# A change to a kernel

A Trainium2 kernel in raw Bass. Each change is traced through the code before it is run; then its result is given, and at the end why.

## The inputs

From the reference program:

~~~python
kernel_name = 'mk_early_fusion_d1_tok_img768_r4_a693d9'
~~~

The reference program's inputs, by name, type and shape:

~~~text
x: float32 [64, 12, 224, 224]
txt: float32 [64, 32, 192]
L0_tok_channel_weights: float32 [12, 192]
L0_attn_norm_scale: float32 [192]
L0_attn_norm_bias: float32 [192]
L0_attn_W_attn: float32 [192, 576]
L0_attn_b_attn: float32 [576]
L0_attn_W_proj: float32 [192, 192]
L0_attn_b_proj: float32 [192]
L0_attn_sinks: float32 [12]
L0_attn_rezero: float32 [1]
L0_ffn_gate_w: float32 [8, 192]
L0_ffn_w13: float32 [8, 1024, 192]
L0_ffn_w2: float32 [8, 192, 512]
L0_ffn_norm_w: float32 [8, 192]
~~~

## The kernel

This version passes the check below. Parts that the changes do not touch are left out, as marked.

~~~python
import math
from contextlib import ExitStack
import numpy as np
import concourse.bass as bass
from concourse import mybir
IMG, PATCH, CH = 224, 16, 12
SIDE = IMG // PATCH
HALF = PATCH // 2
GRP = 4
NG = CH // GRP
XP = GRP * SIDE * 2
XF = HALF * IMG
D = 192
# ... lines 14 to 17 left out
TT = T // 2
IMG1 = SIDE * SIDE - TT
C = D // 2
C1 = C + 1
E, TOPK, HID = 8, 2, 512
# ... lines 23 to 27 left out
SUB = 4
ROWS = TT * SUB
def capacity(tokens):
    return int(math.ceil(1.25 * TOPK * tokens / E))
def constants(tokens):
# ... lines 33 to 57 left out
    for par in range(2):
        for s in range(2):
            filler[:, par, s, COL_ID] = tokens + (par * T + 2 * q + s) % ROWS
# ... lines 61 to 77 left out
    def __init__(self, half, par, lag=0):
        self.par = (par - lag) % 2
# ... lines 80 to 83 left out
def wait(eng, sem, value):
    if not (isinstance(value, int) and value <= 0):
        eng.wait_ge(sem, value)
# ... lines 87 to 90 left out
def build(nc, x, txt, chan_w, norm_scale, norm_bias, w_attn, b_attn, w_proj, b_proj, sinks,
# ... lines 92 to 100 left out
    TILES = CAP // ROWS
    assert FILLS * T == CAP and TILES * ROWS == CAP and TILES % 2 == 0 and B % 2 == 0
    assert CAP % (2 * T) == 0
    moe_rows = nc.dram_tensor("moe_rows", [SLOTS + 2 * ROWS, RW], fp32).ap()
    ctx = ExitStack()
    with ctx:
        def sb(name, shape, dt=fp32):
            return ctx.enter_context(nc.sbuf_tensor(name, shape, dt))
        def sem(name):
            return ctx.enter_context(nc.semaphore(name))
        bank = [ctx.enter_context(nc.psum_tensor(f"bank{i}", [128, 512], fp32)) for i in range(8)]
        cos = sb("cos", [TT, 2, 8])
        sin = sb("sin", [TT, 2, 16])
        ident = sb("ident", [128, 128])
        ident_r = sb("ident_r", [128, 128], fp32r)
        mask_q0 = sb("mask_q0", [TT, 4, TT], fp32r)
        mask_k = sb("mask_k", [TT, 4, TT], fp32r)
        sel = sb("sel", [128, HEADS, TT + 1], fp32r)
        split = sb("split", [128, 4])
        small = sb("small", [128, 2 * E + 2])
        minus_half = sb("minus_half", [TT, 4])
        before = sb("before", [TT, TT], bf16)
        ones = sb("ones", [TT, TT], bf16)
        patch = sb("patch", [XP, SIDE])
        filler = sb("filler", [TT, 2, 2, RW], u32)
        chan = sb("chan", [XP, NG, D])
# ... lines 127 to 134 stand in the diff
        sink_key = sb("sink_key", [128, HEADS])
        sink_hi = sb("sink_hi", [128, HEADS], fp32r)
        sink_ones = sb("sink_ones", [128, HEADS])
        gate = sb("gate", [C, 2, E])
        arena = sb("arena", [128, 2 * NG * XF])
        xin = [arena[0:XP, NG * XF * i:NG * XF * (i + 1)].rearrange("p (g f) -> p g f", g=NG) for i in range(2)]
        pooled = [sb(f"pooled{i}", [XP, NG, SIDE]) for i in range(2)]
        spread = sb("spread", [XP, NG, SIDE * SIDE])
        h = [sb(f"h{i}", [TT, 2, D]) for i in range(2)]
        h_keep = [sb(f"h_keep{i}", [TT, 2, D]) for i in range(2)]
        st1 = sb("st1", [TT, 2, 6])
        mv1 = sb("mv1", [TT, 2, 2])
        rstd1 = sb("rstd1", [TT, 2])
        minus_mean1 = sb("minus_mean1", [TT, 2])
        shifted1 = sb("shifted1", [TT, 2])
        var1 = sb("var1", [TT, 2])
        xn = sb("xn", [TT, 2, 2, C1])
# ... lines 152 to 157 stand in the diff
        pieces = sb("pieces", [128, 16 * HID + 4 * ROWS], fp32r)
        QF, KF = HEADS * T, PAIRS * 2 * (TT + 1)
        assert 2 * (QF + KF) <= 16 * HID + 4 * ROWS
        q_t = [pieces[:, QF * i:QF * (i + 1)].rearrange("p (a n) -> p a n", a=HEADS) for i in range(2)]
        k_t = [pieces[:, 2 * QF + KF * i:2 * QF + KF * (i + 1)].rearrange("p (a t n) -> p a t n", a=PAIRS, t=2)
               for i in range(2)]
        top = sb("top", [TT, 2, HEADS])
        shift = sb("shift", [TT, 2, 128])
        shift_hi = sb("shift_hi", [128, T], fp32r)
        shift_t = sb("shift_t", [128, T], fp32r)
        prob = sb("prob", [128, HEADS * T])
        staging, start = {}, 0
        for name, rows, width in (("mask_q0", TT, 4 * TT), ("mask_k", TT, 4 * TT), ("sel", 128, HEADS * (TT + 1)),
                                  ("before", TT, TT), ("sink_col", 128, HEADS)):
# ... lines 172 to 177 left out
        yn = sb("yn", [TT, 2, 2, C1])
        yn_t = sb("yn_t", [C1, 2, T])
# ... lines 180 to 187 left out
        xf_t = sb("xf_t", [C, 2, T])
# ... lines 189 to 205 left out
        taken = 0
        def view(parts, a, b):
            nonlocal taken
            taken += a * b
            assert taken <= 2 * NG * XF
            return arena[0:parts, taken - a * b:taken].rearrange("p (a b) -> p a b", a=a)
        w_raw = view(128, 2, 2 * HID)
        xr = [view(TT, SUB, RW) for _ in range(2)]
        z = view(TT, SUB, 256)
        act_g = view(128, 2, ROWS)
        hid = view(128, 4, ROWS)
        xw = view(TT, SUB, D)
        ys = [view(TT, SUB, D) for _ in range(2)]
        nw = sb("nw", [128, 2])
# ... lines 220 to 225 stand in the diff
        rms2 = sb("rms2", [TT, SUB])
        za_hi, za_lo, zb_hi, zb = (pieces[:, 16 * HID + ROWS * i:16 * HID + ROWS * (i + 1)] for i in range(4))
        w_slot = [sb(f"w_slot{i}", [TT, SUB]) for i in range(2)]
        who = [sb(f"who{i}", [TT, SUB], u32) for i in range(2)]
        loaded = sem("loaded")
        cleared = sem("cleared")
        prepared = sem("prepared")
        fold_done = sem("fold_done")
        folded = sem("folded")
        bias_placed = sem("bias_placed")
        held = sem("held")
        step0 = sem("step0")
        x_loaded = [sem(f"x_loaded{i}") for i in range(2)]
        txt_loaded = [sem(f"txt_loaded{i}") for i in range(2)]
# ... lines 240 to 271 left out
        ln2_step, ln2_done = sem("ln2_step"), sem("ln2_done")
        xf_turned, xf_ready = sem("xf_turned"), sem("xf_ready")
        gated, ranked, gaps_made, gate_exp = (sem(n) for n in ("gated", "ranked", "gaps_made", "gate_exp"))
        indexed = sem("indexed")
        hots_summed, ranks_made = sem("hots_summed"), sem("ranks_made")
        route_step = sem("route_step")
        weights_made, row_whole, ranks_read = sem("weights_made"), sem("row_whole"), sem("ranks_read")
        seen_counted = sem("seen_counted")
        routed = sem("routed")
        w_loaded = sem("w_loaded")
        w_rounded = sem("w_rounded")
        w_split = sem("w_split")
        rows_loaded = [sem(f"rows_loaded{i}") for i in range(2)]
        squared, rms_sum, rms_made, z_scaled, z_made = (sem(n) for n in ("squared", "rms_sum", "rms_made", "z_scaled", "z_made"))
# ... lines 286 to 296 stand in the diff
            for dst, src in (
                (cos[:, :, :], const["cos"]), (sin[:, :, :], const["sin"]), (ident[:, :], const["ident"]),
                (split[:, :], const["split"]), (small[:, :], const["small"]),
                (patch[:, :], const["patch"]), (filler[:, :, :, :], const["filler"]),
# ... lines 301 to 307 stand in the diff
            ):
                with nc.allow_non_contiguous_dma(reason="columns of a few vectors"):
                    sp.dma_start(dst, src).then_inc(loaded, 16)
            for g in range(NG):
                sp.dma_start(chan[:, g, :], chan_w[GRP * g:GRP * (g + 1), :].unsqueeze(1)
                             .to_broadcast([GRP, SIDE * 2, D])).then_inc(loaded, 16)
            for name in ("mask_q0", "mask_k", "sel", "before"):
                src = const[name]
                if len(src.shape) == 3:
                    src = src.rearrange("p a b -> p (a b)")
                sp.dma_start(staging[name], src).then_inc(loaded, 16)
            sp.wait_ge(cleared, 1)
            sp.dma_start(w_out[0:C, :, :], w_proj.rearrange("(c p) n -> p c n", p=C)).then_inc(loaded, 16)
            sp.dma_start(w_out[C:C1, 1, :], b_proj.rearrange("(a n) -> a n", a=1)).then_inc(loaded, 16)
            for r in range(2):
                sp.dma_start(sink_key[2 * HEADS + r:2 * HEADS + r + 1, :],
                             sinks.rearrange("(a n) -> a n", a=1)).then_inc(loaded, 16)
            sp.wait_ge(loaded, 16 * N_SMALL)
            sp.dma_start(out[TOKENS:TOKENS + ROWS, :].rearrange("(p s) n -> p s n", s=SUB),
                         filler[:, 0, 0, 0:D].bitcast(fp32).unsqueeze(1).to_broadcast([TT, SUB, D])
                         ).then_inc(spare_set, 16)
            sp.dma_start(moe_rows[SLOTS:SLOTS + 2 * ROWS, :].rearrange("(a p s) n -> p a (s n)", p=TT, s=2),
# ... lines 330 to 336 stand in the diff
        def load_image(sp, at):
            wait(sp, x_pooled, NG * (at.b - 1))
            sp.dma_start(xin[at.par][:, :, :], x_img[at.b, :, :, :]).then_inc(x_loaded[at.par], 16)
        def load_text(sp, at):
            wait(sp, ln1_done, at.b - 1)
            wait(sp, h_kept, at.b - 1)
            sp.dma_start(h[at.par][IMG1:TT, 1, :], txt[at.b, :, :]).then_inc(txt_loaded[at.par], 16)
        def fill_slots(sp, at):
            wait(sp, filled[at.par], 16 * at.half)
            sp.dma_start(rows_e[at.b, :, :, :],
                         filler[:, at.par, :, :].bitcast(fp32).rearrange("p s n -> p (s n)")
                         .unsqueeze(1).to_broadcast([TT, E, 2 * RW])).then_inc(filled[at.par], 16)
        def store_h2(sp, at):
            sp.wait_ge(h2_made, at.b + 1)
            sp.dma_start(out_b[at.b, :, :, :], h2[at.par][:, :, :]).then_inc(h2_stored[at.par], 16)
        def setup_vector(dve):
# ... lines 353 to 360 left out
            for tile in (w_qkv[C:C1, :, :], pieces[:, 0:2 * QF].bitcast(fp32), k_t[0][:, :, :, TT:TT + 1].bitcast(fp32), k_t[1][:, :, :, TT:TT + 1].bitcast(fp32),
# ... lines 362 to 366 left out
            for tile in (xn[:, :, :, C:C1], yn[:, :, :, C:C1], shift[:, :, 2 * HEADS:2 * HEADS + 2],
# ... lines 368 to 376 left out
            nc.vector.tensor_scalar(sink_tok[:, :], sink_tok[:, :], 4.0, None, ALU.mult)
            done(nc.vector.tensor_scalar(sink_ones[:, :], sink_key[:, :], 4.0, None, ALU.mult))
# ... lines 379 to 382 left out
            done(nc.vector.scalar_tensor_tensor(out=sink_ones[:, :], in0=sink_hi[:, :].bitcast(fp32), scalar=split[:, 3:4],
                                                in1=sink_ones[:, :], op0=ALU.mult, op1=ALU.add))
# ... lines 385 to 389 left out
            done(nc.vector.tensor_tensor(sink_at, sink_ones[:, :], sink_col, ALU.add))
            dve.wait_ge(fold_done, 1)
            nc.vector.tensor_tensor(b_fold[:, 0:288], bank[0][0:1, 0:288], b_row[:, 0:288], ALU.add)
            nc.vector.tensor_tensor(b_fold[:, 288:576], bank[1][0:1, 0:288], b_row[:, 288:576],
                                    ALU.add).then_inc(folded, 1)
            for c in range(2):
                nc.vector.tensor_scalar(w_qkv[0:C, c, :], w_qkv[0:C, c, :], scale_col[:, c:c + 1], None, ALU.mult)
            nc.vector.tensor_scalar(w_out[:, :, :], w_out[:, :, :], rez[:, 0:1], None,
                                    ALU.mult).then_inc(prepared, 1)
            dve.wait_ge(prepared, 1)
            dve.wait_ge(step0, n)
        def setup_tensor(pe):
            pe.wait_ge(loaded, 16 * N_SMALL)
            for half in range(2):
                for c in range(2):
                    last = nc.tensor.matmul(bank[half][0:1, 0:288], bias_col[:, c:c + 1],
                                            w_qkv[0:C, c, 288 * half:288 * (half + 1)],
# ... lines 407 to 409 left out
            pe.wait_ge(bias_placed, 16)
# ... lines 411 to 414 left out
        def pool_image(dve, at, g):
# ... lines 416 to 418 left out
            ins = nc.vector.tensor_reduce(
                pooled[at.par][:, g, :],
                xin[at.par][:, g, 0:XF // 2].rearrange("p (r j c) -> p j r c", r=HALF // 2, c=PATCH), AX.XY, ALU.add)
# ... lines 422 to 424 left out
        def row_stats(dve, at, src, norm):
# ... lines 426 to 435 left out
            nc.vector.tensor_scalar(minus_mean[:, :], mv[:, :, 0:1].rearrange("p a b -> p (a b)"), -1.0, None, ALU.mult)
            nc.vector.tensor_scalar(var[:, :], mv[:, :, 1:2].rearrange("p a b -> p (a b)"), LN_EPS, None,
                                    ALU.add).then_inc(step, 1)
# ... lines 439 to 442 left out
        def rotate(dve, at, t):
# ... lines 444 to 447 left out
            nc.vector.tensor_tensor(rot_c[:, t, :].rearrange("p (a k) -> p a k", k=8), src.rearrange("p (a k) -> p a k", k=8),
                                    cos[:, t, :].unsqueeze(1).to_broadcast([TT, 48, 8]), ALU.mult)
            nc.vector.tensor_tensor(rot_s[:, t, :].rearrange("p (a k) -> p a k", k=16), src.rearrange("p (a k) -> p a k", k=16),
                                    sin[:, t, :].unsqueeze(1).to_broadcast([TT, 24, 16]), ALU.mult).then_inc(qk_read[t], 1)
        def split_qk(dve, at, r):
# ... lines 453 to 457 left out
            if k < 3:
                for side in range(2):
                    lo = slice(64 * side, 64 * side + 64)
                    dst = q_t[at.par][lo, :, :].rearrange("p (a s) n -> p a s n", s=2)[:, 2 * k:2 * k + 2, side, :]
                    ins = nc.vector.scalar_tensor_tensor(
                        out=dst, in0=hi[lo, :].bitcast(fp32).rearrange("p (a n) -> p a n", a=2), scalar=split[lo, 0:1],
                        in1=src[lo, 0:4 * TT].rearrange("p (a n) -> p a n", a=2), op0=ALU.mult, op1=ALU.add)
            else:
                kk = k - 3
                dst = k_t[at.par][:, 2 * kk:2 * kk + 2, :, 0:TT].rearrange("p a t n -> p (a t) n")
                ins = nc.vector.scalar_tensor_tensor(
                    out=dst, in0=hi[:, :].bitcast(fp32).rearrange("p (a n) -> p a n", a=4), scalar=split[:, 1:2],
                    in1=src[:, 0:4 * TT].rearrange("p (a n) -> p a n", a=4), op0=ALU.mult, op1=ALU.add)
# ... lines 471 to 482 left out
        def make_shift(dve, at):
# ... lines 484 to 486 left out
            for part in range(2):
                ins = nc.vector.tensor_tensor(shift[:, :, HEADS * part:HEADS * (part + 1)], top[:, :, :],
                                              sink_tok[:, :].unsqueeze(1).to_broadcast([TT, 2, HEADS]), ALU.max)
            ins.then_inc(shift_made, 1)
        def split_shift(dve, at):
            dve.wait_ge(shift_rounded, at.b + 1)
            wait(dve, scored_t[8], at.b)
            nc.vector.scalar_tensor_tensor(out=shift_t[:, :], in0=shift_hi[:, :].bitcast(fp32), scalar=split[:, 2:3],
                                           in1=bank[7][:, 0:T], op0=ALU.mult, op1=ALU.add).then_inc(shift_ready, 1)
        def normalize(dve, at, t):
# ... lines 497 to 503 left out
            for c in range(2):
                ins = nc.vector.tensor_tensor(yn[:, t, c, 0:C].rearrange("p (a k) -> p a k", k=HD), src[:, 6 * c:6 * c + 6, 0:HD],
                                              rden[:, t, 6 * c:6 * c + 6].unsqueeze(2).to_broadcast([TT, 6, HD]), ALU.mult)
            ins.then_inc(y_normed, 1)
        def residual(dve, at):
# ... lines 509 to 513 left out
            nc.vector.tensor_tensor(h2[at.par][:, :, :], bank[5][0:TT, 0:2 * D].rearrange("p (t n) -> p t n", t=2),
                                    h_keep[at.par][:, :, :], ALU.add).then_inc(h2_made, 1)
# ... lines 516 to 518 left out
        def choose(dve, at):
# ... lines 520 to 528 left out
            nc.vector.tensor_tensor(gap[:, :], best[:, :, 1:2].rearrange("p a b -> p (a b)"),
                                    best[:, :, 0:1].rearrange("p a b -> p (a b)"), ALU.subtract).then_inc(gaps_made, 1)
# ... lines 531 to 539 left out
            nc.vector.tensor_tensor(hot_sum[:, :, :], hot[:, :, 0, :], hot[:, :, 1, :], ALU.add).then_inc(hots_summed, 1)
        def weigh(dve, at):
            n = at.b + 1
            dve.wait_ge(gate_exp, n)
            nc.vector.tensor_scalar(gden[:, :], gexp[:, :], 1.0, None, ALU.add).then_inc(route_step, 1)
# ... lines 545 to 547 left out
            nc.vector.tensor_tensor(gw[:, :, 1:2].rearrange("p a b -> p (a b)"), gexp[:, :],
                                    gw[:, :, 0:1].rearrange("p a b -> p (a b)"), ALU.mult).then_inc(weights_made, 1)
            dve.wait_ge(weights_made, n)
            nc.vector.tensor_tensor(wpick[:, :, :, :].rearrange("p t k e -> p (t k) e"), hot[:, :, :, :].rearrange("p t k e -> p (t k) e"),
                                    gw[:, :, :].rearrange("p t k -> p (t k)").unsqueeze(2).to_broadcast([TT, 4, E]),
                                    ALU.mult).then_inc(route_step, 1)
            dve.wait_ge(route_step, 8 * at.b + 5)
            nc.vector.tensor_tensor(row[at.par][:, :, COL_W:COL_W + E], wpick[:, :, 0, :], wpick[:, :, 1, :], ALU.add)
# ... lines 556 to 558 left out
            nc.vector.tensor_scalar(token[:, :], token[:, :], float(T), None, ALU.add)
        def assign(dve, at):
# ... lines 561 to 563 left out
            nc.vector.tensor_scalar(over[:, :, :], ranks, float(CAP), float(FAR), ALU.is_ge, ALU.mult)
            nc.vector.tensor_tensor(place[:, :, :], ranks, small[0:TT, 0:E].unsqueeze(1).to_broadcast([TT, 2, E]),
                                    ALU.add).then_inc(route_step, 1)
            dve.wait_ge(route_step, 8 * at.b + 6)
            nc.vector.tensor_tensor(place[:, :, :], place[:, :, :], over[:, :, :], ALU.add).then_inc(ranks_read, 1)
            dve.wait_ge(ranks_read, n)
            for k in range(2):
                ins = nc.vector.tensor_tensor(pick[:, :, k, :], hot[:, :, k, :], place[:, :, :], ALU.mult)
            ins.then_inc(route_step, 1)
            dve.wait_ge(route_step, 8 * at.b + 7)
            nc.vector.tensor_reduce(slot_f[:, :], pick[:, :, :, :].rearrange("p t k e -> p (t k) e"), AX.X,
                                    ALU.add).then_inc(route_step, 1)
            dve.wait_ge(route_step, 8 * at.b + 8)
            nc.vector.tensor_copy(slot[at.par][:, :], slot_f[:, :]).then_inc(routed, 1)
            nc.vector.tensor_tensor(seen[:, :], seen[:, :], hot_sum[:, 0, :], ALU.add).then_inc(seen_counted, 1)
            dve.wait_ge(seen_counted, 2 * at.b + 1)
            nc.vector.tensor_tensor(seen[:, :], seen[:, :], hot_sum[:, 1, :], ALU.add).then_inc(seen_counted, 1)
        def fold_image(pool, at, g):
            pool.wait_ge(x_loaded[at.par], 16 * (at.half + 1))
            mid = XF // 2
            nc.gpsimd.tensor_tensor(xin[at.par][:, g, 0:mid], xin[at.par][:, g, 0:mid], xin[at.par][:, g, mid:XF],
                                    ALU.add).then_inc(x_folded, 1)
        def spread_patches(pool, at):
            wait(pool, h_summed, at.b)
            for g in range(NG):
                pool.wait_ge(x_pooled, NG * at.b + g + 1)
                ins = nc.gpsimd.tensor_tensor(spread[:, g, :].rearrange("p (i j) -> p i j", j=SIDE),
                                              pooled[at.par][:, g, :].unsqueeze(1).to_broadcast([XP, SIDE, SIDE]),
                                              patch[:, :].unsqueeze(2).to_broadcast([XP, SIDE, SIDE]), ALU.mult)
            ins.then_inc(x_spread, 1)
        def inverse_std(pool, at, norm):
# ... lines 595 to 599 left out
            nc.gpsimd.tensor_tensor(shifted[:, :], minus_mean[:, :], rstd[:, :], ALU.mult).then_inc(step, 1)
        def add_rotation(pool, at, t):
# ... lines 602 to 605 left out
            for half in range(2):
                dst = qk[:, t, :, :, 8 * half:8 * half + 8]
                a = rot_c[:, t, :].rearrange("p (a s k) -> p a s k", s=2, k=8)[:, :, half, :].unsqueeze(2)
                b = rot_s[:, t, :].rearrange("p (a s k) -> p a s k", s=2, k=8)[:, :, 1 - half, :].unsqueeze(2)
                a, b = (v.to_broadcast([TT, 2 * HEADS, 4, 8]) for v in (a, b))
                nc.gpsimd.tensor_tensor(dst, a, b, ALU.add).then_inc(qk_rotated[t], 1)
        def copy_h(act, at):
# ... lines 613 to 616 left out
            nc.scalar.activation(h[at.par][:, 0, :], bank[6][0:TT, 0:D], ACT.Copy)
            nc.scalar.activation(h[at.par][0:IMG1, 1, :], bank[6][0:IMG1, D:2 * D], ACT.Copy).then_inc(h_copied, 1)
        def norm1_apply(act, at):
            act.wait_ge(ln1_step, 5 * (at.b + 1))
            wait(act, xn_turned, at.b)
            for t in range(2):
                ins = nc.scalar.activation(xn[:, t, :, 0:C], h[at.par][:, t, :].rearrange("p (c k) -> p c k", c=2),
                                           ACT.Identity, scale=rstd1[:, t:t + 1], bias=shifted1[:, t:t + 1])
            ins.then_inc(ln1_done, 1)
        def norm2_apply(act, at):
            act.wait_ge(ln2_step, 5 * (at.b + 1))
            wait(act, scattered[at.par], 64 * at.half)
            for t in range(2):
                ins = nc.scalar.activation(row[at.par][:, t, 0:D], h2[at.par][:, t, :], ACT.Identity,
                                           scale=rstd2[:, t:t + 1], bias=shifted2[:, t:t + 1])
            ins.then_inc(ln2_done, 1)
        def keep_h(act, at):
# ... lines 634 to 636 left out
            nc.scalar.activation(h_keep[at.par][:, :, :], h[at.par][:, :, :], ACT.Copy).then_inc(h_kept, 1)
        def copy_xn(act, at):
            act.wait_ge(xn_turned, at.b + 1)
            wait(act, v_made, at.b)
            nc.scalar.activation(xn_t[:, :, :], bank[6][0:C1, 0:2 * T].rearrange("p (c n) -> p c n", c=2),
                                 ACT.Copy).then_inc(xn_ready, 1)
        def copy_v(act, at):
            act.wait_ge(v_made, at.b + 1)
            wait(act, attended[2], at.b - 1)
            nc.scalar.activation(val[at.par][0:TT, :, :, 0:HD].rearrange("p t a k -> p (t a) k"),
                                 bank[6][0:TT, 0:2 * D].rearrange("p (a k) -> p a k", k=HD), ACT.Copy).then_inc(v_ready, 1)
        def round_qk(act, at, r):
# ... lines 649 to 654 left out
            nc.scalar.activation(rounded[r % 2][:, :], bank[bank_of("turn", r)][:, 0:4 * TT], ACT.Copy).then_inc(qk_rounded, 1)
        def round_shift(act, at):
            act.wait_ge(shift_turned, at.b + 1)
            wait(act, shift_ready, at.b)
            nc.scalar.activation(shift_hi[:, :], bank[7][:, 0:T], ACT.Copy).then_inc(shift_rounded, 1)
        def exp_scores(act, at, k):
# ... lines 661 to 665 left out
            if m < 2:
                p = 2 * g + m
                nc.scalar.activation(prob0[:, 2 * p:2 * p + 2, :], src[0:TT + 1, 0:2 * T].rearrange("p (a n) -> p a n", a=2),
                                     ACT.Exp, scale=0.25).then_inc(probed[k], 1)
            else:
                nc.scalar.activation(prob1[:, 4 * g:4 * g + 4, :], src[0:TT, 0:4 * TT].rearrange("p (a n) -> p a n", a=4),
                                     ACT.Exp, scale=0.25).then_inc(probed[k], 1)
        def copy_y(act, at):
            act.wait_ge(attended[2], at.b + 1)
            wait(act, y_turned[1], at.b)
            nc.scalar.activation(y_t[:, 0:2, :], bank[4][:, 0:2 * T].rearrange("p (a n) -> p a n", a=2), ACT.Copy)
            nc.scalar.activation(y_t[:, 2, :], bank[5][:, 0:T], ACT.Copy).then_inc(y_copied, 1)
        def copy_yn(act, at):
            act.wait_ge(yn_turned, at.b + 1)
            wait(act, projected, at.b)
            nc.scalar.activation(yn_t[:, :, :], bank[4][0:C1, 0:2 * T].rearrange("p (c n) -> p c n", c=2),
                                 ACT.Copy).then_inc(yn_ready, 1)
        def copy_xf(act, at):
            act.wait_ge(xf_turned, at.b + 1)
            wait(act, gated, at.b)
            nc.scalar.activation(xf_t[:, :, :], bank[7][0:C, 0:2 * T].rearrange("p (c n) -> p c n", c=2),
                                 ACT.Copy).then_inc(xf_ready, 1)
# ... lines 688 to 700 left out
        def turn_xn(pe, at):
            n = at.b + 1
            pe.wait_ge(ln1_done, n)
            for c in range(2):
                for t in range(2):
                    ins = nc.tensor.transpose(bank[6][0:C1, T * c + TT * t:T * c + TT * (t + 1)], xn[:, t, c, :], ident[0:TT, 0:TT])
            ins.then_inc(xn_turned, 1)
        def make_qk(pe, at, t):
# ... lines 709 to 712 left out
            for c in range(2):
                ins = nc.tensor.matmul(bank[6 + t][0:TT, 0:2 * D], xn_t[:, c, TT * t:TT * (t + 1)], w_qkv[:, c, 0:2 * D],
                                       start=(c == 0), stop=(c == 1))
            ins.then_inc(qk_made[t], 1)
        def make_v(pe, at):
            n = at.b + 1
            pe.wait_ge(qk_read[0], n)
            for t in range(2):
                for c in range(2):
                    ins = nc.tensor.matmul(bank[6][0:TT, D * t:D * (t + 1)], xn_t[:, c, TT * t:TT * (t + 1)],
                                           w_qkv[:, c, 2 * D:3 * D], start=(c == 0), stop=(c == 1))
# ... lines 724 to 752 left out
        def score(pe, at, last, k):
# ... lines 754 to 765 left out
            else:
                kk = k - 3
                for a in range(2):
                    hh = 2 * kk + a
                    nc.tensor.matmul(dst[0:TT, T * a:T * (a + 1)], q_t[at.par][:, hh, TT:T], k_t[at.par][:, kk, :, 0:TT],
                                     start=(a == 0), stop=False, skip_group_check=True)
                ins = nc.tensor.matmul(dst[0:TT, 0:2 * T].rearrange("p (a n) -> p a n", a=2)[:, :, TT:T], ident_r[0:TT, 0:TT],
                                       mask_q0[:, 0:2, :], start=False, stop=True, skip_group_check=True)
# ... lines 774 to 804 left out
        def attend(pe, at, g):
# ... lines 806 to 813 left out
            for a in range(4):
                hh = 4 * g + a
                nc.tensor.matmul(dst[32 * a:32 * a + 32, :], val[at.par][:, 0, hh, :], prob0[:, hh, :], start=True, stop=False,
                                 skip_group_check=True)
                ins = nc.tensor.matmul(dst[32 * a:32 * a + 32, TT:T], val[at.par][0:TT, 1, hh, :], prob1[:, hh, :], start=False,
                                       stop=True, skip_group_check=True)
            ins.then_inc(attended[g], 1)
        def after(at, n=1):
# ... lines 822 to 829 left out
        def turn_yn(pe, at):
            n = at.b + 1
            pe.wait_ge(y_normed, 2 * n)
            for c in range(2):
                for t in range(2):
                    ins = nc.tensor.transpose(bank[4][0:C1, T * c + TT * t:T * c + TT * (t + 1)], yn[:, t, c, :], ident[0:TT, 0:TT])
# ... lines 836 to 844 left out
        def turn_xf(pe, at):
# ... lines 846 to 848 left out
            for c in range(2):
                for t in range(2):
                    ins = nc.tensor.transpose(bank[7][0:C, T * c + TT * t:T * c + TT * (t + 1)], row[at.par][:, t, C * c:C * (c + 1)],
# ... lines 852 to 871 left out
        def step_tensor(pe, p, a, m, t, z):
            def half1(items):
                for c, k in items.split():
                    if c == "T" and m:
                        turn_qk(pe, m, t, int(k))
                    elif c == "S" and t:
# ... lines 878 to 931 left out
        def step_scalar(act, p, a, m, t, z):
            def half1(items):
                for c, k in items.split():
                    if c == "T" and m:
                        round_qk(act, m, int(k))
                    elif c == "S" and t:
# ... lines 938 to 1020 left out
        def batches(half, par, known=None):
# ... lines 1022 to 1097 left out
                    ).then_inc(scattered[at.par], 16)
        rows_n = moe_rows.rearrange("(n p s) w -> n p s w", p=TT, s=SUB)
        def load_expert(sp, e, par):
            for dst, src in ((w_raw[:, 0, :], w13_t[e, 0:128, :]), (w_raw[0:64, 1, :], w13_t[e, 128:D, :]),
                             (w_raw[64:128, 1, :], w13_t[e, 128:D, :]),
                             (nw[:, 0:1], norm_w_t[e, 0:128, :]), (nw[0:64, 1:2], norm_w_t[e, 128:D, :]),
                             (nw[64:128, 1:2], norm_w_t[e, 128:D, :]),
                             (w_dn[par][:, :, :], w2_t[e, :, :].rearrange("(j p) n -> p j n", p=128))):
                sp.dma_start(dst, src).then_inc(w_loaded, 16)
        def load_rows(sp, n, par):
            sp.dma_start(xr[par][:, :, :], rows_n[n, :, :, :]).then_inc(rows_loaded[par], 16)
        def round_expert(act, e, par):
            act.wait_ge(w_loaded, 112 * (e + 1))
            wait(act, down, TILES * (e - 1))
# ... lines 1112 to 1125 stand in the diff
            for s in range(SUB):
                ins = nc.scalar.activation(sq[:, s, :], xr[par][:, s, 0:D], ACT.Square, accum_out=ssum[:, s:s + 1])
            ins.then_inc(squared, 1)
        def make_z(dve, n, par):
            dve.wait_ge(rms_made, n + 1)
            wait(dve, zb_turned, n)
            for s in range(SUB):
                ins = nc.vector.tensor_scalar(z[:, s, 0:D], xr[par][:, s, 0:D], rms2[:, s:s + 1], None, ALU.mult)
            ins.then_inc(z_scaled, 1)
            dve.wait_ge(z_scaled, n + 1)
            nc.vector.tensor_copy(z[:, :, D:256], z[:, :, 128:D]).then_inc(z_made, 1)
        def mean_square(dve, n):
            dve.wait_ge(squared, n + 1)
            nc.vector.tensor_scalar(rms[:, :], ssum[:, :], 1.0 / D, RMS_EPS / 4.0, ALU.mult, ALU.add).then_inc(rms_sum, 1)
        def take_numbers(dve, n, par, pair, e):
            wait(dve, added[par], 16 * SUB * pair)
            dve.wait_ge(rows_loaded[par], 16 * (pair + 1))
            hold(dve, y_weighted, n - 1, held)
            nc.vector.tensor_copy(w_slot[par][:, :].unsqueeze(2), xr[par][:, :, bass.ds(COL_W + e, 1)])
            nc.vector.tensor_copy(who[par][:, :].unsqueeze(2),
                                  xr[par][:, :, COL_ID:COL_ID + 1].bitcast(u32)).then_inc(numbered, 1)
        def weigh_x(act, n, par):
            act.wait_ge(numbered, n + 1)
            wait(act, y_weighted, n)
            for s in range(SUB):
                ins = nc.scalar.activation(xw[:, s, :], xr[par][:, s, 0:D], ACT.Copy, scale=w_slot[par][:, s:s + 1])
            ins.then_inc(x_weighted, 1)
        def turn_z(pe, n):
# ... lines 1154 to 1159 stand in the diff
            for s in range(SUB):
                ins = nc.tensor.transpose(bank[5][:, TT * s:TT * (s + 1)], z[:, s, 128:256], ident[0:TT, 0:TT])
            ins.then_inc(zb_turned, 1)
        def round_z(act, n):
            act.wait_ge(za_turned, n + 1)
            nc.scalar.activation(za_hi[:, :], bank[4][:, 0:ROWS], ACT.Copy).then_inc(za_rounded, 1)
            act.wait_ge(zb_turned, n + 1)
            nc.scalar.activation(zb_hi[:, :], bank[5][:, 0:ROWS], ACT.Copy).then_inc(zb_rounded, 1)
        def split_z(dve, n):
            dve.wait_ge(za_rounded, n + 1)
            nc.vector.tensor_tensor(za_lo[:, :], bank[4][:, 0:ROWS], za_hi[:, :].bitcast(fp32), ALU.subtract).then_inc(za_split, 1)
            dve.wait_ge(zb_rounded, n + 1)
            nc.vector.tensor_copy(zb[0:64, :], zb_hi[0:64, :].bitcast(fp32))
            nc.vector.tensor_tensor(zb[64:128, :], bank[5][64:128, 0:ROWS], zb_hi[64:128, :].bitcast(fp32),
                                    ALU.subtract).then_inc(zb_split, 1)
        def expert_up(pe, n, e_par, j):
            if j == 0:
# ... lines 1177 to 1185 stand in the diff
                col = slice(HID * side + 128 * j, HID * side + 128 * (j + 1))
                nc.tensor.matmul(dst, hi[:, 0, col], za_hi[:, :], start=True, stop=False)
                nc.tensor.matmul(dst, hi[:, 0, col], za_lo[:, :], start=False, stop=False)
# ... lines 1189 to 1224 stand in the diff
        def add_rows(pool, n, par, pair):
            pool.wait_ge(y_weighted, n + 1)
            pool.wait_ge(numbered, n + 1)
            if par:
                hold(pool, added[0], 16 * SUB * (pair + 1), held)
            else:
                hold(pool, added[1], 16 * SUB * pair, held)
            for s in range(SUB):
                nc.gpsimd.indirect_dma_start(
                    out=out[:, :], out_offset=bass.IndirectOffsetOnAxis(ap=who[par][:, s:s + 1], axis=0),
                    in_=ys[par][:, s, :], in_offset=None, bounds_check=TOKENS + ROWS - 1, oob_is_err=True,
                    compute_op=ALU.add).then_inc(added[par], 16)
        PT = TILES // 2
        def over_tiles(eng, tile, between=None):
            def expert(e, e_par):
                def pair_of(k):
                    pair = e * PT + k
                    for par in range(2):
                        next_e = e + 1 if par and isinstance(k, int) and k == PT - 1 else e
                        tile(2 * pair + par, e, e_par, par, pair, next_e)
                pair_of(0)
                if between:
                    between(e + 1, 1 - e_par)
# ... lines 1248 to 1255 left out
        def ahead(n, par, pair):
            return n + 1, 1 - par, pair + par
        block = ctx.enter_context(nc.Block())
        @block.sync
        def _(sp):
# ... lines 1261 to 1269 left out
            def tile(n, e, e_par, par, pair, next_e):
                sp.wait_ge(z_made, n + 1)
                sp.wait_ge(x_weighted, n + 1)
                sp.wait_ge(numbered, n + 1)
                load_rows(sp, n + 2, par)
            def between(e, par):
                hold(sp, w_split, e, held)
                hold(sp, down, TILES * (e - 1), held)
# ... lines 1278 to 1280 left out
        def _(pool):
# ... lines 1282 to 1284 left out
                pool.wait_ge(h2_stored[par], 16 * (B // 2))
            pool.wait_ge(spare_set, 32)
            inverse_rms(pool, 0)
            inverse_rms(pool, 1)
            def tile(n, e, e_par, par, pair, next_e):
                inverse_rms(pool, n + 2)
                add_rows(pool, n, par, pair)
            over_tiles(pool, tile)
            for par in range(2):
                pool.wait_ge(added[par], 16 * SUB * E * PT)
        @block.vector
        def _(dve):
            setup_vector(dve)
            steps(dve, step_vector)
            mean_square(dve, 0)
            make_z(dve, 0, 0)
            split_expert(dve, 0, 0)
            split_z(dve, 0)
            take_numbers(dve, 0, 0, 0, 0)
            mean_square(dve, 1)
            def tile(n, e, e_par, par, pair, next_e):
# ... lines 1306 to 1314 stand in the diff
            over_tiles(dve, tile, lambda e, par: split_expert(dve, e, par))
        @block.scalar
        def _(act):
            act.wait_ge(prepared, 1)
            steps(act, step_scalar)
            round_expert(act, 0, 0)
            square_rows(act, 0, 0, 0)
            round_z(act, 0)
            square_rows(act, 1, 1, 0)
            def tile(n, e, e_par, par, pair, next_e):
# ... lines 1325 to 1333 stand in the diff
        def _(pe):
            setup_tensor(pe)
            steps(pe, step_tensor)
            pe.wait_ge(w_split, 1)
            turn_z(pe, 0)
# ... lines 1339 to 1347 stand in the diff
    import concourse.bacc as bacc
    from concourse.bass_utils import run_bass_kernel_spmd
    def host(name):
        return np.asarray(inputs[name])
    batches = host("x").shape[0]
    tokens = batches * T
    head = np.concatenate([np.arange(0, HD, 2), np.arange(1, HD, 2)])
    cols = np.concatenate([np.arange(2 * HEADS)[:, None] * HD + head, 2 * D + np.arange(D).reshape(HEADS, HD)]).reshape(-1)
    wrap = list(range(E)) + [0]
    arrays = {
        "x": host("x"), "txt": host("txt"), "chan_w": host("L0_tok_channel_weights"),
        "norm_scale": host("L0_attn_norm_scale"), "norm_bias": host("L0_attn_norm_bias"),
        "w_attn": host("L0_attn_W_attn")[:, cols], "b_attn": host("L0_attn_b_attn")[cols],
# ... lines 1361 to 1374 left out
    out = nc.dram_tensor("out", [tokens + ROWS, D], mybir.dt.float32, kind="ExternalOutput").ap()
# ... lines 1376 to 1378 left out
~~~

## The check

Each version is built for the chip and then run in the instruction-level simulator with its race detector on. The run must end, and the outputs must be finite and agree with the reference within bounds. A version can fail by a data race, a semaphore race, a deadlock, NaN or inf, wrong values, a read of memory that it has not written, or a refusal by the build. The simulator fills memory that was never written with NaN and refuses most reads of bytes that still belong to an earlier tile.

## Change 1, to the kernel above

~~~diff
--- before.py
+++ after.py
@@ -127,8 +127,6 @@
         scale_col = sb("scale_col", [C, 2])
         bias_col = sb("bias_col", [C, 2])
         w_qkv = sb("w_qkv", [C1, 2, 3 * D])
-        b_row = sb("b_row", [1, 3 * D])
-        b_fold = sb("b_fold", [1, 3 * D])
         w_out = sb("w_out", [C1, 2, D])
         rez = sb("rez", [C1, 1])
         sink_tok = sb("sink_tok", [TT, HEADS])
@@ -152,6 +150,7 @@
         xn_t = sb("xn_t", [C1, 2, T])
         rot_c = sb("rot_c", [TT, 2, 2 * D])
         rot_s = sb("rot_s", [TT, 2, 2 * D])
+        b_row, b_fold = (r[0:1, :, :].rearrange("p t n -> p (t n)")[:, 0:3 * D] for r in (rot_c, rot_s))
         qk = sb("qk", [TT, 2, 2 * HEADS, 4, HD])
         val = [sb(f"val{i}", [TT + 1, 2, HEADS, 32]) for i in range(2)]
         rounded = [sb(f"rounded{i}", [128, 4 * TT], fp32r) for i in range(2)]
@@ -220,6 +219,8 @@
         w_hi, w_lo = ([pieces[:, 4 * HID * i:4 * HID * (i + 1)].rearrange("p (a n) -> p a n", a=2) for i in pair]
                       for pair in ((0, 1), (2, 3)))
         w_dn = [prob[:, 4 * D * i:4 * D * (i + 1)].rearrange("p (j n) -> p j n", j=4) for i in range(2)]
+        w_dn2 = [sb(f"w_dn2_{i}", [128, 4, 2, D], fp32r) for i in range(2)]
+        hid2 = sb("hid2", [128, 4, 2, ROWS], fp32r)
         sq = prob[0:TT, 8 * D:(8 + SUB) * D].rearrange("p (s n) -> p s n", s=SUB)
         ssum = sb("ssum", [TT, SUB])
         rms = sb("rms", [TT, SUB])
@@ -286,11 +287,13 @@
         za_turned, zb_turned = sem("za_turned"), sem("zb_turned")
         za_rounded, zb_rounded = sem("za_rounded"), sem("zb_rounded")
         za_split, zb_split = sem("za_split"), sem("zb_split")
-        gate_up = [sem(f"gate_up{j}") for j in range(4)]
+        gate_up = sem("gate_up")
         silued = sem("silued")
-        hid_made = [sem(f"hid_made{j}") for j in range(4)]
+        hid_made = sem("hid_made")
+        hid_high = sem("hid_high")
+        hid_low = sem("hid_low")
         down = sem("down")
-        numbered, x_weighted, y_weighted = sem("numbered"), sem("x_weighted"), sem("y_weighted")
+        numbered, x_weighted, y_begun, y_weighted = (sem(x) for x in ("numbered", "x_weighted", "y_begun", "y_weighted"))
         added = [sem(f"added{i}") for i in range(2)]
         N_SMALL = 25
         def setup_sync(sp):
@@ -301,7 +304,7 @@
                 (scale_col[:, :], norm_scale.rearrange("(c p) -> p c", p=C)),
                 (bias_col[:, :], norm_bias.rearrange("(c p) -> p c", p=C)),
                 (w_qkv[0:C, :, :], w_attn.rearrange("(c p) n -> p c n", p=C)),
-                (b_row[:, :], b_attn.rearrange("(a n) -> a n", a=1)),
+                (b_row, b_attn.rearrange("(a n) -> a n", a=1)),
                 (rez[:, :], rezero.rearrange("(a n) -> a n", a=1).to_broadcast([C1, 1])),
                 (sink_tok[:, :], sinks.rearrange("(a n) -> a n", a=1).to_broadcast([TT, HEADS])),
                 (gate[:, :, :], gate_t.rearrange("(c p) n -> p c n", p=C)),
@@ -330,7 +333,7 @@
                          filler[:, 0, :, :].bitcast(fp32).rearrange("p s n -> p (s n)").unsqueeze(1)
                          .to_broadcast([TT, 2 * ROWS // T, 2 * RW])).then_inc(spare_set, 16)
             sp.wait_ge(folded, 1)
-            sp.dma_start(w_qkv[C:C1, 1, :], b_fold[:, :]).then_inc(bias_placed, 16)
+            sp.dma_start(w_qkv[C:C1, 1, :], b_fold).then_inc(bias_placed, 16)
         x_img = x.rearrange("b (g c) (q r) w -> b (c q) g (r w)", g=NG, r=HALF)
         out_b = out[0:TOKENS, :].rearrange("(b t p) n -> b p t n", t=2, p=TT)
         rows_e = moe_rows[0:SLOTS, :].rearrange("(e f p s) n -> f p e (s n)", e=E, p=TT, s=2)
@@ -1112,14 +1115,15 @@
             if isinstance(e, int) and e == 0:
                 act.wait_ge(scored_t[8], B)
             for c in range(2):
-                ins = nc.scalar.activation(w_hi[par][:, c, :], w_raw[:, c, :], ACT.Copy, scale=nw[:, c:c + 1])
-            ins.then_inc(w_rounded, 1)
+                nc.scalar.activation(w_hi[par][:, c, :], w_raw[:, c, :], ACT.Copy, scale=nw[:, c:c + 1])
+            nc.scalar.activation(w_dn2[par][:, :, 0, :], w_dn[par][:, :, :], ACT.Copy).then_inc(w_rounded, 1)
         def split_expert(dve, e, par):
             dve.wait_ge(w_rounded, e + 1)
             for c in range(2):
-                ins = nc.vector.scalar_tensor_tensor(out=w_lo[par][:, c, :], in0=w_raw[:, c, :], scalar=nw[:, c:c + 1],
-                                                     in1=w_hi[par][:, c, :].bitcast(fp32), op0=ALU.mult, op1=ALU.subtract)
-            ins.then_inc(w_split, 1)
+                nc.vector.scalar_tensor_tensor(out=w_lo[par][:, c, :], in0=w_raw[:, c, :], scalar=nw[:, c:c + 1],
+                                               in1=w_hi[par][:, c, :].bitcast(fp32), op0=ALU.mult, op1=ALU.subtract)
+            nc.vector.tensor_tensor(w_dn2[par][:, :, 1, :], w_dn[par][:, :, :], w_dn2[par][:, :, 0, :].bitcast(fp32),
+                                    ALU.subtract).then_inc(w_split, 1)
         def square_rows(act, n, par, pair):
             act.wait_ge(rows_loaded[par], 16 * (pair + 1))
             wait(act, rms_sum, n)
@@ -1154,6 +1158,7 @@
             pe.wait_ge(z_made, n + 1)
             wait(pe, za_split, n)
             wait(pe, zb_split, n)
+            wait(pe, y_weighted, n - 1)
             for s in range(SUB):
                 ins = nc.tensor.transpose(bank[4][:, TT * s:TT * (s + 1)], z[:, s, 0:128], ident[0:TT, 0:TT])
             ins.then_inc(za_turned, 1)
@@ -1177,9 +1182,9 @@
                 pe.wait_ge(za_split, n + 1)
                 pe.wait_ge(zb_split, n + 1)
             if j >= 2:
-                pe.wait_ge(hid_made[j - 2], n + 1)
+                pe.wait_ge(hid_made, 4 * n + j - 1)
             else:
-                wait(pe, hid_made[j + 2], n)
+                wait(pe, hid_made, 4 * n + j - 1)
             hi, lo = w_hi[e_par], w_lo[e_par]
             for side in range(2):
                 dst = bank[2 * (j % 2) + side][:, 0:ROWS]
@@ -1189,36 +1194,54 @@
                 nc.tensor.matmul(dst, lo[:, 0, col], za_hi[:, :], start=False, stop=False)
                 nc.tensor.matmul(dst, hi[:, 1, col], zb[:, :], start=False, stop=False)
                 ins = nc.tensor.matmul(dst, lo[:, 1, col], zb[:, :], start=False, stop=True)
-            ins.then_inc(gate_up[j], 1)
+            ins.then_inc(gate_up, 1)
         def silu(act, n, j):
-            act.wait_ge(gate_up[j], n + 1)
+            act.wait_ge(gate_up, 4 * n + j + 1)
             if j >= 2:
-                act.wait_ge(hid_made[j - 2], n + 1)
+                act.wait_ge(hid_made, 4 * n + j - 1)
             else:
-                wait(act, hid_made[j + 2], n)
+                wait(act, hid_made, 4 * n + j - 1)
             nc.scalar.activation(act_g[:, j % 2, :], bank[2 * (j % 2)][:, 0:ROWS], ACT.Silu).then_inc(silued, 1)
         def make_hid(dve, n, j):
             dve.wait_ge(silued, 4 * n + j + 1)
+            nc.vector.tensor_tensor(hid[:, j, :], bank[2 * (j % 2) + 1][:, 0:ROWS], act_g[:, j % 2, :], ALU.mult).then_inc(hid_made, 1)
+        def high_hid(act, n, j):
+            act.wait_ge(hid_made, 4 * n + j + 1)
             if j == 0:
-                wait(dve, down, n)
-            nc.vector.tensor_tensor(hid[:, j, :], bank[2 * (j % 2) + 1][:, 0:ROWS], act_g[:, j % 2, :], ALU.mult).then_inc(hid_made[j], 1)
+                wait(act, down, n)
+            nc.scalar.activation(hid2[:, j, 0, :], hid[:, j, :], ACT.Copy).then_inc(hid_high, 1)
+        def low_hid(dve, n, j):
+            dve.wait_ge(hid_high, 4 * n + j + 1)
+            nc.vector.tensor_tensor(hid2[:, j, 1, :], hid[:, j, :], hid2[:, j, 0, :].bitcast(fp32),
+                                    ALU.subtract).then_inc(hid_low, 1)
+        DOWN = (6, 7, 4, 5)
         def expert_down(pe, n, e_par):
             wait(pe, y_weighted, n)
-            for j in range(4):
-                pe.wait_ge(hid_made[j], n + 1)
-                for s in range(SUB):
-                    ins = nc.tensor.matmul(bank[6 + s // 2][0:TT, D * (s % 2):D * (s % 2 + 1)], hid[:, j, TT * s:TT * (s + 1)],
-                                           w_dn[e_par][:, j, :], start=(j == 0 and s % 2 == 0), stop=(j == 3),
-                                           skip_group_check=True)
+            for j, pair in ((0, 0), (1, 0), (2, 0), (0, 1), (1, 1), (2, 1), (3, 0), (3, 1)):
+                if pair == 0:
+                    pe.wait_ge(hid_low, 4 * n + j + 1)
+                elif j == 0:
+                    pe.wait_ge(za_split, n + 2)
+                    pe.wait_ge(zb_split, n + 2)
+                for s in (2 * pair, 2 * pair + 1):
+                    at = slice(TT * s, TT * (s + 1))
+                    nc.tensor.matmul(bank[DOWN[s]][0:TT, 0:2 * D], hid2[:, j, 0, at],
+                                     w_dn2[e_par][:, j, :, :].rearrange("p c n -> p (c n)"),
+                                     start=(j == 0), stop=False)
+                    ins = nc.tensor.matmul(bank[DOWN[s]][0:TT, 0:D], hid2[:, j, 1, at], w_dn2[e_par][:, j, 0, :],
+                                           start=False, stop=(j == 3))
             ins.then_inc(down, 1)
         def weigh_rows(dve, n, par):
             dve.wait_ge(down, n + 1)
             dve.wait_ge(x_weighted, n + 1)
-            for s in range(SUB):
-                ins = nc.vector.scalar_tensor_tensor(
-                    out=ys[par][:, s, :], in0=bank[6 + s // 2][0:TT, D * (s % 2):D * (s % 2 + 1)], scalar=w_slot[par][:, s:s + 1],
-                    in1=xw[:, s, :], op0=ALU.mult, op1=ALU.add)
-            ins.then_inc(y_weighted, 1)
+            for part in range(2):
+                for s in range(SUB):
+                    ins = nc.vector.scalar_tensor_tensor(
+                        out=ys[par][:, s, :], in0=bank[DOWN[s]][0:TT, D * part:D * (part + 1)], scalar=w_slot[par][:, s:s + 1],
+                        in1=ys[par][:, s, :] if part else xw[:, s, :], op0=ALU.mult, op1=ALU.add)
+                ins.then_inc(y_weighted if part else y_begun, 1)
+                if not part:
+                    dve.wait_ge(y_begun, n + 1)
         def inverse_rms(pool, n):
             pool.wait_ge(rms_sum, n + 1)
             nc.gpsimd.tensor_tensor(rms2[:, :], rms[:, :], minus_half[:, 0:SUB], ALU.pow).then_inc(rms_made, 1)
@@ -1306,9 +1329,13 @@
                 n1, par1, pair1 = ahead(n, par, pair)
                 make_hid(dve, n, 0)
                 make_z(dve, n1, par1)
-                for j in range(1, 4):
+                for j in range(1, 3):
                     make_hid(dve, n, j)
+                    low_hid(dve, n, j - 1)
                 split_z(dve, n1)
+                make_hid(dve, n, 3)
+                low_hid(dve, n, 2)
+                low_hid(dve, n, 3)
                 take_numbers(dve, n1, par1, pair1, next_e)
                 mean_square(dve, n + 2)
                 weigh_rows(dve, n, par)
@@ -1325,9 +1352,13 @@
                 n1, par1, pair1 = ahead(n, par, pair)
                 silu(act, n, 0)
                 weigh_x(act, n, par)
-                for j in range(1, 4):
+                for j in range(1, 3):
                     silu(act, n, j)
+                    high_hid(act, n, j - 1)
                 round_z(act, n + 1)
+                silu(act, n, 3)
+                high_hid(act, n, 2)
+                high_hid(act, n, 3)
                 square_rows(act, n + 2, par, pair + 1)
             over_tiles(act, tile, lambda e, par: round_expert(act, e, par))
         @block.tensor
@@ -1339,9 +1370,10 @@
             def tile(n, e, e_par, par, pair, next_e):
                 if par == 0:
                     pe.wait_ge(w_split, e + 1)
-                for j in range(4):
+                for j in range(3):
                     expert_up(pe, n, e_par, j)
                 turn_z(pe, n + 1)
+                expert_up(pe, n, e_par, 3)
                 expert_down(pe, n, e_par)
             over_tiles(pe, tile)
 def kernel(**inputs):
~~~

### Trace

1. The diff, hunk by hunk.
 - `b_row`, `b_fold` lose their buffers and become row 0 of `rot_c`, `rot_s`; the setup DMAs use the new views.
 - New fp32r buffers `w_dn2` (two of [128, 4, 2, D]) and `hid2` ([128, 4, 2, ROWS]).
 - `gate_up` and `hid_made` become single semaphores; `hid_high`, `hid_low`, `y_begun` are new.
 - `round_expert` and `split_expert` also fill `w_dn2`.
 - `turn_z` gains a wait on `y_weighted`.
 - `expert_up`, `silu`, `make_hid` count 4 per tile; `high_hid`, `low_hid` are new.
 - `expert_down` writes banks 6, 7, 4, 5; `weigh_rows` runs two parts.
 - Vector and scalar tiles put `make_hid`/`silu` 3 after `split_z`/`round_z`; the tensor tile puts `expert_up(…, 3)` after `turn_z(pe, n + 1)`.

2. Bias views. A row of `rot_c` holds 2·2·192 = 768 values and 576 are taken. Could `rotate` overwrite `rot_s` while the DMA still reads `b_fold`? The DMA increments `bias_placed`, and the tensor queue runs `pe.wait_ge(bias_placed, 16)` before its steps. `rotate` consumes the qk product made after that. The `b_row` reads precede `folded` on the same chain. Closed, as far as printed lines go.

3. Space. Growth is 12288 bytes for `w_dn2`, plus 32·ROWS for `hid2`, minus 4608. The total cannot be formed, since T and many buffers are in omitted lines.

4. `w_dn2`. ACT writes half 0 after `w_loaded` reaches 112(e+1), which covers the seven loads, `w_dn` included. `wait(act, down, TILES * (e - 1))` retires expert e-2, the last reader of that parity. DVE writes half 1 after `w_rounded`. PE waits `w_split` ≥ e+1. The reload of `w_dn` sits behind `hold(sp, w_split, e, held)`. All reads are of written bytes.

5. Counters. At tile 0, j=0 and 1 wait for -1 and 0, which are skipped; j=2 waits 1, j=3 waits 2. At tile 5, j=0 waits 19, which is `make_hid(4, 2)`, the previous user of banks 0 and 1; j=3 waits 22, which is `make_hid(5, 1)`, the previous user of banks 2 and 3. DVE alone increments `hid_made`, so each value has one meaning.

6. `hid` and `hid2`. `low_hid` reads DVE's own `hid` after `hid_high`, which followed `hid_made`, so the same-engine read has a semaphore behind it. `high_hid` at j=0 waits `down` ≥ n before rewriting `hid2`. DVE has waited `down` in the previous `weigh_rows`. Without a `down` wait, may `make_hid(n, 0)` overwrite `hid` too early? DVE passed `hid_high` 4n in the previous tile's `low_hid`, so ACT's reads are over.

7. Banks 4 and 5. `turn_z(n+1)` waits `y_weighted` ≥ n, so `weigh_rows(n-1)` has finished reading them. `expert_down` pair 1 waits `za_split` and `zb_split` ≥ n+2, the completed reads of tile n+1's transposes. Each bank gets one start at j=0 over 384 columns; the later 192-column products add into columns already written, and the Trainium skill's PSUM page says a start clears the whole bank's bits. Here each bank has a single group, so nothing is lost.

8. `weigh_rows`. Part 0 gives hi·hi + lo·hi + `xw`; part 1 adds hi·lo in place after `y_begun` ≥ n+1. The values are right, and the old `ys` transfer was awaited by `take_numbers`.

9. Waiting cycle? In tile n PE runs up 0, 1, 2, turn, up 3, down. ACT runs silu 0, 1, high 0, silu 2, high 1, round_z, silu 3, high 2, 3. DVE does `make_z` after `make_hid` 0, then hid 1, low 0, hid 2, low 1, split_z, hid 3. `turn_z` needs `z_made` n+2, available after `make_hid` 0. Up 3 needs only `hid_made` 4n+2. No cycle appears.

10. Moved `expert_up(…, 3)`. It reads `za_hi[:, :]`, `za_lo[:, :]` and `zb[:, :]` of tile n. These are single views: `za_hi, za_lo, zb_hi, zb = (pieces[:, 16 * HID + ROWS * i:…] for i in range(4))`. Who rewrites them for tile n+1? `round_z(act, n + 1)` does `act.wait_ge(za_turned, n + 2)` and then writes `za_hi`; `split_z(dve, n1)` writes `za_lo` and `zb`. Formerly all four `expert_up` calls preceded `turn_z(n+1)` on PE. The tensor page says matmuls complete in program order, so `za_turned` n+2 also meant that all four were done. Now up 3 stands behind the increment that releases the writer.

11. Does any other wait order it? For tile 0: PE issues the four transposes into bank 4, `za_turned` reaches 2, then the bank 5 transposes, `zb_turned` reaches 2, then up 3 with ten matmuls reading `za_hi`, `za_lo`, `zb`. ACT, past `high_hid(0, 1)`, has waited `hid_made` ≥ 2 and `gate_up` ≥ 3 (up 2 only). On `za_turned` 2 it writes `za_hi` at once. The wait on `gate_up` ≥ 4, which marks up 3 complete, is in `silu(act, 0, 3)`, after `round_z`. On DVE, `split_z` waits `za_rounded` and `zb_rounded`; the wait implying up 3 is `silued` ≥ 4 in `make_hid(dve, 0, 3)`, after `split_z`. In the other direction, up 3's waits are `hid_made` ≥ 2 and nothing on tile 1's rounding, since its split waits sit under j == 0. So reads and writes of the same `pieces` bytes are unordered both ways, in every tile.

12. Weighing. Counters, banks, `hid2`, weights and bias views close. The `za_hi`/`za_lo`/`zb` overwrite against `expert_up(…, 3)` exists on every schedule from tile 0. Wrong values could follow from it, but the unordered access is met first. A data race is forecast.

Verdict before the run: it fails with a data race (chance of passing: 4 in 100).

### Result

The version failed with a data race.

~~~text
RaceCondition: Single-core race (core 0)
WRITE(pieces) without proper synchronization with prior op READ(pieces) which is PE instruction #11130, but this WRITE is only synchronized with PE instructions through #11118.
Prior Instruction I-8672 :  PE Matmult out=[dt.float32@bank3_set:[[512, 128], [1, 456]]] in=[dt.float32r@pieces_set+8192:[[10016, 128], [1, 456]], dt.float32r@pieces_set+4992:[[10016, 128], [1, 128]]] start_tensor_calc=False stop_tensor_calc=False tile_size=(128, 128) tile_position=(0, 0) 
Current Instruction I-5463 : ACT Activation wait:S[za_turned]>=2 out=[dt.float32r@pieces_set+8192:[[10016, 128], [1, 456]]] in=[dt.float32@bank4_set:[[512, 128], [1, 456]], 0, 1, 0] func=ActivationFunctionType.Copy  update:S[za_rounded]++1
~~~

## Trying a fix

Step 11 found it: I-5463 is `round_z(act, 1)` writing `za_hi` past `za_turned` 2, and I-8672 is a bank 3 matmul of `expert_up(pe, 0, e_par, 3)`. The moved call needs a completion wait; `gate_up` at 4n in `round_z` supplies it, also for `split_z` through `za_rounded`.

~~~diff
--- before.py
+++ after.py
@@ -1167,4 +1167,5 @@
             ins.then_inc(zb_turned, 1)
         def round_z(act, n):
+            wait(act, gate_up, 4 * n)
             act.wait_ge(za_turned, n + 1)
             nc.scalar.activation(za_hi[:, :], bank[4][:, 0:ROWS], ACT.Copy).then_inc(za_rounded, 1)
~~~

`round_z(act, n + 1)` now waits for 4n + 4, the last matmul of `expert_up` 3 in tile n, which needs only `hid_made` 4n + 2, already made. No cycle arises, and `round_z(act, 0)` skips the wait. `za_lo` and `zb` follow through the rounding counts. The remaining risk is what the early stop hid: `expert_down` drops `skip_group_check`, and its stop covers only columns 0:D. Passing is more likely than not. Chance of passing: 73 in 100.

The patched version passed the check.

The pass confirms the cause. It also shows that the dropped `skip_group_check` is accepted; the patched version was not run on a chip. The patch cures the fault and keeps `expert_up` 3 behind `turn_z`, giving up the overlap of tile n+1's rounding with `expert_up` 3. "needs only `hid_made` 4n + 2" is too narrow: on the tensor queue that call also stands behind the waits of `turn_z(pe, n + 1)`.

## Why change 1 failed

The rule, which the message applies to ACT and PE here, is that an engine's write must be synchronized with every earlier read of its bytes by another engine. Before the change, all four `expert_up` calls stood ahead of the releasing transposes, so matmul completion in program order covered their reads.

A chip could be harmed too: the Trainium skill's overview page calls unsynced concurrent access to the same memory a real hazard. `expert_up` 3 could read tile 1's `za_hi`.

The trace in hindsight. Steps 10 and 11 decided it and hold. Step 2 rested partly on left-out lines, as it says, and step 3 left the space total open; the failing build reached the simulator, so space was no obstacle. The first run stopped at the race and did not test the later order of steps 7 and 8 or the absence of a cycle in step 9. The patched version ran to the end with those parts unchanged, apart from the added wait. The sum in step 8 leaves out a factor: each part multiplies its bank columns by `w_slot` before it adds. The message does not name the unordered `za_lo` and `zb` writes that step 11 adds; in the patched version `split_z` follows the new wait through `za_rounded`, so they are covered as well.

To carry over. When a call is moved behind the instruction whose semaphore frees its operands for rewriting, check whether the writer's remaining waits still imply that the moved reads are complete.
